# A change to a kernel

A Trainium2 kernel in raw Bass. Each change is traced through the code before it is run; then its result is given, and at the end why.

## The inputs

From the reference program:

~~~python
kernel_name = 'mk_macaron_d2_jaxref_r8_4e11c7'
~~~

The reference program's inputs, by name, type and shape:

~~~text
L0_attn_hidden_states: float32 [1, 1024, 512]
L0_attn_w_qkv: float32 [768, 512]
L0_attn_b_qkv: float32 [768]
L0_attn_w_dense: float32 [512, 512]
L0_attn_b_dense: float32 [512]
L0_ffn_gate_w: float32 [16, 512]
L0_ffn_bias: float32 [16]
L0_ffn_Wg: float32 [16, 256, 512]
L0_ffn_Wu: float32 [16, 256, 512]
L0_ffn_Wd: float32 [16, 512, 256]
L0_ffn_Sg: float32 [256, 512]
L0_ffn_Su: float32 [256, 512]
L0_ffn_Sd: float32 [512, 256]
L1_attn_Wqkv: float32 [512, 384]
L1_attn_bqkv: float32 [384]
L1_attn_Wo: float32 [128, 512]
L1_attn_bo: float32 [512]
L1_ffn_up: float32 [16, 32, 128]
L1_ffn_down: float32 [16, 128, 32]
L1_ffn_perm: int32 [512]
~~~

## The kernel

This version passes the check below. Parts that the changes do not touch are left out, as marked.

~~~python
from contextlib import ExitStack
import concourse.bass as bass
from concourse import mybir
ALU = mybir.AluOpType
ACT = mybir.ActivationFunctionType
AX = mybir.AxisListType
F32 = mybir.dt.float32
F32R = mybir.dt.float32r
BF16 = mybir.dt.bfloat16
I32 = mybir.dt.int32
U32 = mybir.dt.uint32
P = 128
S = 1024
H = 512
T = S // P
KT = H // P
CH = 512
NCH = S // CH
EPS = 1e-5
E = 16
# ... lines 21 to 34 left out
ROUTE_COLS = 2 * T - 1 + TOPK + E
# ... lines 36 to 53 left out
    def load_x(self, sp, rows, more=None):
# ... lines 55 to 112 left out
    def __init__(self, sem, name="norm"):
# ... lines 114 to 145 left out
def some(count):
    return not isinstance(count, int) or count > 0
def moe_layer(m, name):
# ... lines 149 to 151 left out
    with ExitStack() as ctx:
        def sb(what, shape, dt=F32):
            return ctx.enter_context(nc.sbuf_tensor(f"{name}_{what}", shape, dt))
        def sem(what):
            return m.semaphore(f"{name}_{what}")
# ... lines 157 to 174 left out
        with ExitStack() as part:
            def sb(what, shape, dt=F32):
                return part.enter_context(nc.sbuf_tensor(f"{name}_{what}", shape, dt))
            def pb(what, shape, dt=F32):
                return part.enter_context(nc.psum_tensor(f"{name}_{what}", shape, dt))
# ... lines 180 to 188 left out
            consts = sb("consts", [P, ROUTE_COLS])
# ... lines 190 to 196 left out
            mask = sb("mask", [P, T, E], BF16)
# ... lines 198 to 201 left out
            before = sb("before", [P, P], BF16)
# ... lines 203 to 206 left out
            first = sb("first", [P, E])
# ... lines 208 to 512 left out
def routed_blocks(m, name, sem, xn_rows, acc_rows, raw, raw_in, load_raw, down_w,
                  silu, z, zt_hi, zt_lo, token_of, expert_of, raw_at, first_of):
    nc = m.nc
    with ExitStack() as ctx:
        def sb(what, shape, dt=F32):
            return ctx.enter_context(nc.sbuf_tensor(f"{name}_{what}", shape, dt))
        def pb(what, shape, dt=F32):
            return ctx.enter_context(nc.psum_tensor(f"{name}_{what}", shape, dt))
# ... lines 521 to 643 left out
        def _(act):
            def step(b, c):
# ... lines 646 to 671 left out
                if there(b + 2):
# ... lines 673 to 675 left out
                    ks, tokens = halves(s)
# ... lines 677 to 684 left out
        def _(dve):
            def step(b, c):
# ... lines 687 to 703 left out
                if there(b + 2):
                    ks, tokens = halves(s)
# ... lines 706 to 714 left out
def butterfly_layer(m, name, out):
# ... lines 716 to 718 left out
    TC = CH // P
    with ExitStack() as ctx:
        def sb(what, shape, dt=F32):
            return ctx.enter_context(nc.sbuf_tensor(f"{name}_{what}", shape, dt))
        def pb(what, shape, dt=F32):
            return ctx.enter_context(nc.psum_tensor(f"{name}_{what}", shape, dt))
        def sem(what):
            return m.semaphore(f"{name}_{what}")
# ... lines 727 to 754 left out
        def _(sp):
            sp.dma_start(perm_row_i[:, :], m.dram["perm"].rearrange("(a h) -> a h", a=1).broadcast_to([P, H])).then_inc(perm_in, 16)
            sp.dma_start(perm_col_i[:, :], m.dram["perm_col"]).then_inc(perm_in, 16)
            sp.dma_start(index_row[:, :], m.dram["index_row"].rearrange("(a h) -> a h", a=1).broadcast_to([P, H])).then_inc(perm_in, 16)
            sp.dma_start(index_col[:, :], m.dram["index_col"]).then_inc(perm_in, 16)
            sp.dma_start(up[:, :, :], m.dram["up"]).then_inc(w_in, 16)
            sp.dma_start(down[:, :, :], m.dram["down"]).then_inc(w_in, 16)
# ... lines 762 to 778 left out
        def _(pe):
# ... lines 780 to 789 left out
            def outputs(n):
# ... lines 791 to 793 left out
                pe.wait_ge(d_lo_done, (t // TC + 1) * KT)
# ... lines 795 to 833 left out
        def _(act):
            for t in range(T):
                hi_tile(m, act, nm, dn[t % 2], t)
            for u in range(UNITS + 1):
# ... lines 838 to 843 left out
                if u >= 1:
                    c, j = divmod(u - 1, KT)
                    act.wait_ge(dn_done, u)
                    nc.scalar.copy(d_hi[:, j, c * CH:(c + 1) * CH], dn[(u - 1) % 2][:, :]).then_inc(d_hi_done, 1)
        @block.vector
        def _(dve):
            def read(n):
# ... lines 851 to 854 left out
                else:
                    t = n - UNITS
                    nc.vector.scalar_tensor_tensor(out=m.x[:, t, :], in0=io[n % 2][:, :], scalar=0.5, in1=m.x[:, t, :],
                                                   op0=ALU.mult, op1=ALU.add).then_inc(io_read, 1)
# ... lines 859 to 868 left out
            for u in range(UNITS + 1):
# ... lines 870 to 872 left out
                if u >= 1:
                    c, j = divmod(u - 1, KT)
                    dve.wait_ge(d_hi_done, u)
                    nc.vector.tensor_tensor(d_lo[:, j, c * CH:(c + 1) * CH], dn[(u - 1) % 2][:, :],
                                            d_hi[:, j, c * CH:(c + 1) * CH].bitcast(F32), ALU.subtract).then_inc(d_lo_done, 1)
            for n in range(UNITS + TC, UNITS + T):
                read(n)
def full_attention_layer(m, name):
# ... lines 881 to 883 left out
    with ExitStack() as ctx:
        def sb(what, shape, dt=F32):
            return ctx.enter_context(nc.sbuf_tensor(f"{name}_{what}", shape, dt))
        def pb(what, shape, dt=F32):
            return ctx.enter_context(nc.psum_tensor(f"{name}_{what}", shape, dt))
        def sem(what):
            return m.semaphore(f"{name}_{what}")
# ... lines 891 to 903 left out
        top = sb("top", [P, T])
# ... lines 905 to 907 left out
        prob = [sb(f"prob{s}", [P, S]) for s in range(2)]
# ... lines 909 to 912 left out
        sc = [pb(f"sc{s}", [P, S]) for s in range(2)]
# ... lines 914 to 920 left out
        sc_done, top_done, bias_done, prob_done = sem("sc_done"), sem("top_done"), sem("bias_done"), sem("prob_done")
        pt_done, pt_hi_done, pt_lo_done = sem("pt_done"), sem("pt_hi_done"), sem("pt_lo_done")
        inv_done = sem("inv_done")
        TC = CH // P
# ... lines 925 to 927 left out
        def _(sp):
            sp.dma_start(w_raw[:, :, :], m.dram["w1_qkv"]).then_inc(w_in, 16)
            sp.dma_start(wo_raw[:, :], m.dram["w1_out"]).then_inc(w_in, 16)
            sp.dma_start(b_qkv[:, :], m.dram["b1_qkv"]).then_inc(b_in, 16)
            sp.dma_start(b_out[:, :], m.dram["b1_out"].rearrange("(a h) -> a h", a=1).broadcast_to([P, H])).then_inc(b_in, 16)
            m.clear_stale(sp)
        @block.gpsimd
        def _(pool):
            rstd_gpsimd(m, pool, nm)
            pool.wait_ge(w_half, 2)
            nc.gpsimd.tensor_tensor(w_lo[:, :, :], w_raw[:, :, :], w_hi[:, :, :].bitcast(F32), ALU.subtract).then_inc(w_ready, 1)
            nc.gpsimd.tensor_tensor(wo_lo[:, :], wo_raw[:, :], wo_hi[:, :].bitcast(F32), ALU.subtract).then_inc(w_ready, 1)
# ... lines 940 to 944 left out
        def _(pe):
# ... lines 946 to 956 left out
            def scores(t):
# ... lines 958 to 964 left out
                last.then_inc(sc_done, 1)
# ... lines 966 to 973 left out
            def attend(c):
                pe.wait_ge(pt_lo_done, NCH * TC * (c + 1))
# ... lines 976 to 1001 left out
        def _(act):
            for t in range(T):
                hi_tile(m, act, nm, sc[t % 2][:, 0:CH], t)
                if t == 1:
                    act.wait_ge(w_in, 32)
                    nc.scalar.copy(w_hi[:, :, :], w_raw[:, :, :]).then_inc(w_half, 1)
                if t == 2:
                    nc.scalar.copy(wo_hi[:, :], wo_raw[:, :]).then_inc(w_half, 1)
# ... lines 1010 to 1024 left out
            def upper(t):
                for c in range(NCH):
                    act.wait_ge(pt_done, NCH * t + c + 1)
                    nc.scalar.copy(pt_hi[:, c * TC:(c + 1) * TC, t * P:(t + 1) * P],
                                   pt[:, c * CH:(c + 1) * CH].rearrange("p (k c) -> p k c", k=TC)).then_inc(pt_hi_done, 1)
            act.wait_ge(vt_done, 1)
            nc.scalar.copy(v_hi[:, :], pt[:, :]).then_inc(v_hi_done, 1)
# ... lines 1032 to 1036 left out
            for c in range(NCH):
                act.wait_ge(pj_done, PROJ + c + 1)
                nc.scalar.copy(o_hi[:, c * CH:(c + 1) * CH], pj[c][:, :]).then_inc(o_hi_done, 1)
        @block.vector
        def _(dve):
            normalise_vector(m, dve, nm, lambda t: lo_tile(m, dve, nm, sc[t % 2][:, 0:CH], t))
            for u in range(2 * NCH):
# ... lines 1044 to 1046 left out
                nc.vector.scalar_tensor_tensor(out=qk_lo[a][:, cols], in0=pj[u % 2][:, :], scalar=b_qkv[:, a:a + 1],
                                               in1=qk_hi[a][:, cols].bitcast(F32), op0=ALU.add, op1=ALU.subtract).then_inc(qk_read, 1)
            def maximum(t):
                dve.wait_ge(sc_done, t + 1)
                nc.vector.tensor_reduce(top[:, t:t + 1], sc[t % 2][:, :], AX.X, ALU.max).then_inc(top_done, 1)
                dve.wait_ge(top_done, t + 1)
                nc.vector.tensor_scalar(bias[:, t:t + 1], top[:, t:t + 1], -SCALE, None, ALU.mult).then_inc(bias_done, 1)
            def lower(t):
                cols = slice(t * P, (t + 1) * P)
                for c in range(NCH):
                    dve.wait_ge(pt_hi_done, NCH * t + c + 1)
                    keys = slice(c * TC, (c + 1) * TC)
                    nc.vector.tensor_tensor(pt_lo[:, keys, cols], pt[:, c * CH:(c + 1) * CH].rearrange("p (k c) -> p k c", k=TC),
                                            pt_hi[:, keys, cols].bitcast(F32), ALU.subtract).then_inc(pt_lo_done, 1)
            maximum(0)
            dve.wait_ge(v_hi_done, 1)
            nc.vector.tensor_tensor(v_lo[:, :], pt[:, :], v_hi[:, :].bitcast(F32), ALU.subtract).then_inc(v_lo_done, 1)
# ... lines 1064 to 1069 left out
            for c in range(NCH):
                dve.wait_ge(o_hi_done, c + 1)
                cols = slice(c * CH, (c + 1) * CH)
                nc.vector.tensor_tensor(o_lo[:, cols], pj[c][:, :], o_hi[:, cols].bitcast(F32), ALU.subtract).then_inc(o_read, 1)
            dve.wait_ge(inv_done, 1)
            dve.wait_ge(x_biased, 1)
            for t in range(T):
                dve.wait_ge(pj_done, PROJ + NCH + t + 1)
                nc.vector.scalar_tensor_tensor(out=m.x[:, t, :], in0=pj[t % 2][:, :], scalar=inv_total[:, t:t + 1],
                                               in1=m.x[:, t, :], op0=ALU.mult, op1=ALU.add).then_inc(x_done, 1)
                next_stats(m, dve, x_done, t + 1, t)
def causal_attention_layer(m, name):
    nc = m.nc
    HD, KV, QPK = 16, 8, 4
# ... lines 1084 to 1086 left out
    Q_PART = (0, 0, 1, 0, 1, 2)
    K_PART = (0, 1, 0, 2, 1, 0)
    STACK = len(Q_PART) * HD
    MROWS = 3
    with ExitStack() as outer:
        def sem(what):
            return m.semaphore(f"{name}_{what}")
        parts_dram = nc.dram_tensor(f"{name}_parts", [3, QK_ROWS, S], BF16, kind="Internal").ap()
        v_all = outer.enter_context(nc.sbuf_tensor(f"{name}_v_all", [P, T, KV, 2 * HD], F32))
        ks = outer.enter_context(nc.sbuf_tensor(f"{name}_ks", [P, KV * S], BF16))
        with ExitStack() as ctx:
            def sb(what, shape, dt=F32):
                return ctx.enter_context(nc.sbuf_tensor(f"{name}_{what}", shape, dt))
            def pb(what, shape, dt=F32):
                return ctx.enter_context(nc.psum_tensor(f"{name}_{what}", shape, dt))
# ... lines 1102 to 1134 left out
            with nc.Block() as block:
                @block.sync
                def _(sp):
                    sp.dma_start(w_raw[:, :, :], m.dram["w_qkv"]).then_inc(w_in, 16)
                    sp.dma_start(swap_raw[:, :], m.dram["swap"]).then_inc(w_in, 16)
                    sp.dma_start(b_qkv[:, :], m.dram["b_qkv"]).then_inc(c_in, 16)
                    sp.dma_start(cos[:, :], m.dram["cos"]).then_inc(c_in, 16)
                    sp.dma_start(sin[:, :], m.dram["sin"]).then_inc(c_in, 16)
# ... lines 1143 to 1153 left out
                def _(pool):
                    rstd_gpsimd(m, pool, nm)
                    nc.gpsimd.memset(v_all[:, :, :, :], 0.0).then_inc(v_init, 1)
                    for k in range(KT):
                        pool.wait_ge(w_half, k + 1)
                        nc.gpsimd.tensor_tensor(w_lo[:, k, :], w_raw[:, k, :], w_hi[:, k, :].bitcast(F32),
                                                ALU.subtract).then_inc(w_ready, 1)
                    pool.wait_ge(v_init, 1)
                    nc.gpsimd.memset(v_all[:, :, :, HD:HD + 1], 1.0).then_inc(v_init, 1)
                    pool.wait_ge(v_init, 2)
                    nc.gpsimd.memset(ks[STACK:STACK + MROWS, :], 1.0).then_inc(v_init, 1)
                    pool.wait_ge(v_init, 3)
                    for n in range(UNITS + 3):
# ... lines 1167 to 1173 left out
                        if n - 2 in number:
# ... lines 1175 to 1178 left out
                            nc.gpsimd.tensor_tensor(rest[r % 2][:, :], turned[r % 2][:, :], part[r % NPB][:, 0, :],
                                                    ALU.subtract).then_inc(rest_done, 1)
                @block.tensor
                def _(pe):
# ... lines 1183 to 1187 left out
                    for n in range(UNITS + 1):
# ... lines 1189 to 1206 left out
                        elif n == V_UNITS[1]:
                            pe.wait_ge(v_read, NCH)
                            for t in range(T):
                                last = nc.tensor.transpose(xp[t * P // CH][:, t * P % CH:t * P % CH + P],
                                                           vt[:, t * P:(t + 1) * P], m.ident[:, :])
                            last.then_inc(vt_done, 1)
                @block.scalar
                def _(act):
                    for t in range(T):
                        hi_tile(m, act, nm, xp[t % 2], t)
                        if 1 <= t <= KT:
                            if t == 1:
                                act.wait_ge(w_in, 32)
                            nc.scalar.copy(w_hi[:, t - 1, :], w_raw[:, t - 1, :]).then_inc(w_half, 1)
                    nc.scalar.copy(swap[:, :], swap_raw[:, :]).then_inc(w_half, 1)
                    act.wait_ge(c_in, 48)
                    for n in range(UNITS + 4):
# ... lines 1224 to 1235 left out
                        if n - 2 in number:
# ... lines 1237 to 1240 left out
                            nc.scalar.copy(part[r % NPB][:, 0, :], turned[r % 2][:, :]).then_inc(p1_done, 1)
                        if n - 3 in number:
                            r = number[n - 3]
                            act.wait_ge(rest_done, r + 1)
                            nc.scalar.copy(part[r % NPB][:, 1, :], rest[r % 2][:, :]).then_inc(p2_done, 1)
                @block.vector
                def _(dve):
                    normalise_vector(m, dve, nm, lambda t: lo_tile(m, dve, nm, xp[t % 2], t))
                    dve.wait_ge(c_in, 48)
                    for n in range(UNITS + 4):
                        j, c = divmod(n, NCH)
                        cols = slice(c * CH, (c + 1) * CH)
                        if n in number:
                            r = number[n]
                            dve.wait_ge(hi_done, r + 1)
                            nc.vector.scalar_tensor_tensor(out=q_lo[r % 2][:, :], in0=pj[n % 2][:, :], scalar=b_qkv[:, j:j + 1],
                                                           in1=q_hi[r % 2][:, :].bitcast(F32), op0=ALU.add,
                                                           op1=ALU.subtract).then_inc(lo_done, 1)
                            if r >= 2:
                                dve.wait_ge(turned_done, r - 1)
                            nc.vector.scalar_tensor_tensor(out=with_cos[r % 2][:, :], in0=pj[n % 2][:, :],
                                                           scalar=b_qkv[:, j:j + 1], in1=cos[:, cols], op0=ALU.add,
                                                           op1=ALU.mult).then_inc(cos_done, 1)
                        if n - 1 in number:
# ... lines 1265 to 1267 left out
                            nc.vector.tensor_tensor(with_sin[r % 2][:, :], rot[r % 2][:, :], sin[:, c * CH:(c + 1) * CH],
                                                    ALU.mult).then_inc(sin_done, 1)
                        if n - 3 in number:
                            r = number[n - 3]
                            dve.wait_ge(p2_done, r + 1)
                            nc.vector.tensor_tensor(part[r % NPB][:, 2, :], rest[r % 2][:, :], part[r % NPB][:, 1, :],
                                                    ALU.subtract).then_inc(p3_done, 1)
                        if n == V_UNITS[1] + 1:
                            dve.wait_ge(vt_done, 1)
                            dve.wait_ge(v_init, 2)
                            for c in range(NCH):
                                nc.vector.tensor_copy(v_all[:, c * (CH // P):(c + 1) * (CH // P), :, 0:HD],
                                                      xp[c][:, :].rearrange("p (t g d) -> p t g d", t=CH // P, g=KV)).then_inc(v_done, 1)
        with ExitStack() as ctx:
            def sb(what, shape, dt=F32):
                return ctx.enter_context(nc.sbuf_tensor(f"{name}_{what}", shape, dt))
            def pb(what, shape, dt=F32):
                return ctx.enter_context(nc.psum_tensor(f"{name}_{what}", shape, dt))
            BANKS = 3
            QG = QPK * S
# ... lines 1288 to 1296 stand in the diff
            best = sb("best", [P, TC, QPK])
            neg = sb("neg", [P, TC, QPK])
            left = sb("left", [P, TC, QPK])
            neg_parts = [sb(f"neg_parts{h}", [P, TC, MROWS, QPK], BF16) for h in range(NCH)]
            neg_turned = [sb(f"neg_turned{h}", [MROWS * QPK, CH], BF16) for h in range(NCH)]
            prob = [sb(f"prob{s}", [P, QPK, CH]) for s in range(2)]
            out_t = sb("out_t", [P, CH])
            inv = sb("inv", [P, TC, QPK])
            sc = [pb(f"sc{s}", [P, CH]) for s in range(BANKS)]
            mx = [pb(f"mx{s}", [P, CH]) for s in range(BANKS)]
            po = pb("po", [P, CH])
            small = pb("small", [P, 2 * CH], BF16)
            small_f = small[:, :].bitcast(F32)
            c_in2, consts, stack_in, first_q_in = sem("c_in2"), sem("consts"), sem("stack_in"), sem("first_q_in")
            mx_done, mx_read, neg_chain, neg_done, neg_turn, neg_read = (
# ... lines 1312 to 1317 stand in the diff
            HALF0 = sum(t < TC for t, _, _ in MAX_UNITS)
            STEPS = [(0, kb) for kb in range(TC)] + [(1, half * TC + kb) for kb in range(TC) for half in range(2)]
            NS = len(STEPS)
# ... lines 1321 to 1326 stand in the diff
                def _(sp):
                    def load(g):
                        for a in range(len(Q_PART)):
                            rows = slice(a * HD, (a + 1) * HD)
                            sp.dma_start(ks[rows, bass.ds(g * S, S)],
                                         parts_dram[K_PART[a], bass.ds(g * HD, HD), :]).then_inc(stack_in, 16)
                            sp.dma_start(qs[rows, bass.ds(g * QG, QG)].rearrange("d (h s) -> d h s", h=QPK),
                                         parts_dram[Q_PART[a], bass.ds(g * (QPK * HD) + KV * HD, QPK * HD), :].rearrange(
                                             "(h d) s -> d h s", h=QPK)).then_inc(stack_in, 16)
                    for a in range(len(Q_PART)):
                        sp.dma_start(ks[a * HD:(a + 1) * HD, 0:S], parts_dram[K_PART[a], 0:HD, :]).then_inc(stack_in, 16)
                    with sp.Fori(1, KV) as g:
                        sp.wait_ge(stack_in, g * (16 * LOADS) - 16 * LOADS // 2)
# ... lines 1340 to 1345 stand in the diff
                            pool.dma_start(qs[STACK + a:STACK + a + 1, bass.ds(gn * QG, QG)].rearrange(
                                "a (h s) -> a h s", h=QPK)[:, :, h * CH:(h + 1) * CH],
                                neg_turned[h][a * QPK:(a + 1) * QPK, :]).then_inc(neg_in[h], 16)
                    def values(g):
# ... lines 1350 to 1365 stand in the diff
                        t, kc, h = MAX_UNITS[i]
                        mu = gn * NMU + i
                        if i == 0:
                            pe.wait_ge(stack_in, gn * (16 * LOADS) + 16 * LOADS // 2)
                            if isinstance(gn, int):
                                pe.wait_ge(first_q_in, 16 * LOADS // 2)
                        if some(mu - (BANKS - 1)):
                            pe.wait_ge(mx_read, mu - (BANKS - 1))
                        w = min(CH, (t + 1) * P - kc * CH)
                        diagonal = t * P < (kc + 1) * CH
                        at = gn * QG + (h * S + t * P)
                        last = nc.tensor.matmul(mx[i % BANKS][:, 0:w], qs[0:STACK, bass.ds(at, P)],
                                                ks[0:STACK, bass.ds(gn * S + kc * CH, w)], start=True, stop=not diagonal)
                        if diagonal:
                            last = nc.tensor.matmul(mx[i % BANKS][:, w - P:w], ident[:, :], mask_qk[:, :], start=False, stop=True)
                        last.then_inc(mx_done, 1)
                    def turn_maxima(gn, h):
                        pe.wait_ge(neg_done, gn * NCH + h + 1)
                        if not isinstance(gn, int) or gn * NCH + h >= 1:
                            pe.wait_ge(neg_read, gn * NCH + h)
                        for u in range(TC):
                            last = nc.tensor.transpose(small[0:MROWS * QPK, u * P:(u + 1) * P],
                                                       neg_parts[h][:, u, :, :].rearrange("p a h -> p (a h)"), ident[:, :])
                        last.then_inc(neg_turn, 1)
                    def scores(g, u, h):
# ... lines 1391 to 1407 stand in the diff
                            pe.wait_ge(po_read, g * NCH + (c + 1))
                        o = max(0, kb * P - c * CH)
                        for h in range(QPK):
                            last = nc.tensor.matmul(po[2 * HD * h:2 * HD * (h + 1), o:CH], v_now[:, kb, :],
                                                    prob[u % 2][:, h, o:CH], start=(kb == 0), stop=(kb == (c + 1) * TC - 1))
                        last.then_inc(pv_done, 1)
                    def turn_output(g, c):
                        pe.wait_ge(po_read, g * NCH + (c + 2))
                        for u in range(TC):
                            last = nc.tensor.transpose(small_f[:, u * P:(u + 1) * P], out_t[:, u * P:(u + 1) * P], m.ident[:, :])
                        last.then_inc(out_turn, 1)
                    def group(g, first, more):
                        for u in range(NS):
                            if u == 0 or u == C0:
                                pe.wait_ge(neg_in[STEPS[u][0]], g * (16 * MROWS) + 16 * MROWS)
                            for h in range(QPK):
                                scores(g, u, h)
                                if more:
                                    maximum(g + 1, UPS * u + h)
                                if h == 2 and u >= 1:
# ... lines 1428 to 1437 stand in the diff
                                pe.wait_ge(ctx_done, g * NCH + 1)
                                turn_maxima(g + 1, 0)
                            if u == C0 + 4:
                                if more:
                                    pe.wait_ge(neg_read, g * NCH + NCH + 1)
# ... lines 1443 to 1449 stand in the diff
                            turn_maxima(0, 0)
                    turn_maxima(0, 1)
                    group(0, True, True)
                    with pe.Fori(1, KV - 1) as g:
                        group(g, False, True)
                    group(KV - 1, False, False)
                    values(KV - 1, NS - 1)
                    pe.wait_ge(ctx_done, KV * NCH)
                    turn_output(KV - 1, 1)
                @block.scalar
                def _(act):
                    def read_maxima(gn, h):
                        act.wait_ge(neg_turn, gn * NCH + h + 1)
# ... lines 1463 to 1468 stand in the diff
                            o = max(0, kb * P - c * CH)
                            if some(g * NS + u):
                                act.wait_ge(pv_done, g * NS + u)
                            for h in range(QPK):
# ... lines 1473 to 1483 stand in the diff
                                          "(h d) s -> d h s", h=QPK)).then_inc(first_q_in, 16)
                    nc.scalar.activation(warm[:, :], m.ident[0:1, 0:1], ACT.Exp).then_inc(exp_done, BANKS)
                    for h in range(NCH):
                        read_maxima(0, h)
                    group(0, True, True)
# ... lines 1489 to 1531 stand in the diff
                        nc.vector.reciprocal(inv[:, :, :], o[:, :, :, HD]).then_inc(inv_done, 1)
                        dve.wait_ge(inv_done, g * NCH + c + 1)
                        nc.vector.tensor_tensor(m.xn[:, c * TC:(c + 1) * TC, bass.ds(g * (QPK * HD), QPK * HD)].rearrange(
                            "p t (h d) -> p t h d", h=QPK), o[:, :, :, 0:HD],
                            inv[:, :, :].unsqueeze(3).broadcast_to([P, TC, QPK, HD]), ALU.mult).then_inc(ctx_done, 1)
# ... lines 1537 to 1574 stand in the diff
                return ctx.enter_context(nc.sbuf_tensor(f"{name}_{what}", shape, dt))
            def pb(what, shape, dt=F32):
                return ctx.enter_context(nc.psum_tensor(f"{name}_{what}", shape, dt))
            wd_raw = sb("wd_raw", [P, KT, H])
            wd_hi = sb("wd_hi", [P, KT, H], F32R)
            wd_lo = sb("wd_lo", [P, KT, H], F32R)
            b_out = sb("b_out", [P, H])
            xp = [pb(f"xpd{s}", [P, CH]) for s in range(2)]
            yp = [pb(f"yp{s}", [P, CH]) for s in range(2)]
            cm = NormSems(sem, "ctx")
            wd_in, wd_half, wd_ready, x_biased, y_done, x_done = (
                sem("wd_in"), sem("wd_half"), sem("wd_ready"), sem("x_biased"), sem("y_done"), sem("x_done"))
            with nc.Block() as block:
                @block.sync
                def _(sp):
                    sp.dma_start(wd_raw[:, :, :], m.dram["w_dense"]).then_inc(wd_in, 16)
                    sp.dma_start(b_out[:, :], m.dram["b_dense"].rearrange("(a h) -> a h", a=1).broadcast_to([P, H])).then_inc(wd_in, 16)
                @block.gpsimd
                def _(pool):
                    pool.wait_ge(wd_half, 1)
                    nc.gpsimd.tensor_tensor(wd_lo[:, :, :], wd_raw[:, :, :], wd_hi[:, :, :].bitcast(F32),
                                            ALU.subtract).then_inc(wd_ready, 1)
# ... lines 1597 to 1611 left out
                def _(act):
# ... lines 1613 to 1615 left out
                    nc.scalar.copy(wd_hi[:, :, :], wd_raw[:, :, :]).then_inc(wd_half, 1)
# ... lines 1617 to 1627 left out
def program(nc, m_in, out, stages):
# ... lines 1629 to 1634 left out
    m.dram = m_in
    layers = {"moe": moe_layer, "causal": causal_attention_layer, "full": full_attention_layer}
    with ExitStack() as ctx:
        def sb(what, shape, dt=F32):
            return ctx.enter_context(nc.sbuf_tensor(what, shape, dt))
# ... lines 1640 to 1643 left out
        m.ident = sb("ident", [P, P])
# ... lines 1645 to 1654 left out
        with nc.Block() as block:
# ... lines 1656 to 1660 left out
            def _(sp):
                sp.dma_start(m.ident[:, :], m.dram["identity"]).then_inc(ident_in, 16)
                m.load_x(sp, m.dram["hidden"])
                sp.wait_ge(ident_in, 16)
        m.have_stats = False
        for n, stage in enumerate(stages):
# ... lines 1667 to 1673 left out
def layout(inputs):
    import numpy as np
    f = np.ascontiguousarray
    i = {k: np.asarray(v) for k, v in inputs.items()}
# ... lines 1678 to 1681 left out
    gate = np.concatenate([i["L0_ffn_Sg"][None], i["L0_ffn_Wg"]])
    up = np.concatenate([i["L0_ffn_Su"][None], i["L0_ffn_Wu"]])
    down = np.concatenate([i["L0_ffn_Sd"][None], i["L0_ffn_Wd"]])
    gu = np.concatenate([gate, up], axis=1).transpose(0, 2, 1)
    d["w_gu"] = f(gu.reshape(NE, KT, P, 2 * FI).transpose(0, 2, 1, 3).reshape(NE, P, GU_COLS))
    d["w_down"] = f(down.transpose(0, 2, 1).reshape(NE, IT, P, H).transpose(0, 2, 1, 3).reshape(NE, P, IT * H))
    router = np.zeros((H, P), np.float32)
# ... lines 1689 to 1694 left out
    w = np.concatenate([w[:, qpk].reshape(-1, H), w[:, :qpk].reshape(-1, H), w[:, qpk + 1].reshape(-1, H)])
    b = np.concatenate([b[:, qpk].reshape(-1), b[:, :qpk].reshape(-1), b[:, qpk + 1].reshape(-1)])
# ... lines 1697 to 1705 left out
    d["w1_out"] = f(i["L1_attn_Wo"])
    d["b1_qkv"] = f(i["L1_attn_bqkv"].reshape(-1, P).T)
    d["b1_out"] = f(i["L1_attn_bo"])
    d["identity"] = np.eye(P, dtype=np.float32)
    lower = (np.arange(E)[None, :] < np.arange(E)[:, None]).astype(np.float32)
    d["tie"] = f(np.broadcast_to(lower.reshape(1, -1), (P, E * E)))
    raw_at = np.arange(E) % RAW * W_COLS
    d["route"] = np.concatenate([P * np.arange(1, T), P * np.arange(T) - S, np.arange(TOPK),
                                 np.diff(raw_at, prepend=0)]).astype(np.float32)
    d["index_row"] = np.arange(H, dtype=np.float32)
    d["index_col"] = f(np.arange(H, dtype=np.float32).reshape(KT, P).T)
    inv_freq = np.float32(1) / np.power(np.float32(1e6), np.arange(0, hd, 2, dtype=np.float32) / np.float32(hd))
    angle = inv_freq.astype(np.float32)[:, None] * np.arange(S, dtype=np.float32)[None, :]
    d["cos"] = f(np.tile(np.cos(angle), (2 * P // hd, 1)).astype(np.float32))
    d["sin"] = f(np.tile(np.sin(angle), (2 * P // hd, 1)).astype(np.float32))
    swap = np.zeros((P, P), np.float32)
    for o in range(P):
        if o % hd < hd // 2:
            swap[o + hd // 2, o] = -1
        else:
# ... lines 1726 to 1732 stand in the diff
    import concourse.bacc as _bacc
    from concourse import mybir as _mybir
    from concourse.bass_utils import run_bass_kernel_spmd as _run
    nc = _bacc.Bacc("TRN2", target_bir_lowering=False, num_devices=1)
    arrays, aps = {}, {}
    for name, a in layout(inputs).items():
        arrays[f"in_{name}"] = a
        aps[name] = nc.dram_tensor(f"in_{name}", a.shape, _mybir.dt.from_np(a.dtype), kind="ExternalInput").ap()
    out = nc.dram_tensor("out", (S, H), _mybir.dt.from_np(_np.dtype("float32")), kind="ExternalOutput").ap()
    program(nc, aps, out, STAGES)
    r = _run(nc, [arrays], core_ids=[0])
    return r.results[0]["out"].reshape(1, S, H)
~~~

## The check

Each version is built for the chip and then run in the instruction-level simulator with its race detector on. The run must end, and the outputs must be finite and agree with the reference within bounds. A version can fail by a data race, a semaphore race, a deadlock, NaN or inf, wrong values, a read of memory that it has not written, or a refusal by the build. The simulator fills memory that was never written with NaN and refuses most reads of bytes that still belong to an earlier tile.

## Change 1, to the kernel above

~~~diff
--- before.py
+++ after.py
@@ -1288,9 +1288,8 @@
             TC = CH // P
             qs = sb("qs", [P, HEADS * S], BF16)
             v_now = sb("v_now", [P, T, 2 * HD])
-            masks = sb("masks", [P, 2, P])
+            later = sb("later", [P, P])
             mask_qk = sb("mask_qk", [P, P], BF16)
-            mask_kq = sb("mask_kq", [P, P], BF16)
             ident = sb("ident", [P, P], BF16)
             warm = sb("warm", [1, 1])
             top = sb("top", [P, NCH, T, QPK])
@@ -1312,6 +1311,7 @@
                 sem("mx_done"), sem("mx_read"), sem("neg_chain"), sem("neg_done"), sem("neg_turn"), sem("neg_read"))
             neg_in = [m.gpsimd_dma_semaphore(f"neg_in{h}", KV * MROWS * 16)[0] for h in range(NCH)]
             sc_done, exp_done, v_ready, pv_done = sem("sc_done"), sem("exp_done"), sem("v_ready"), sem("pv_done")
+            masked = sem("masked")
             po_read, out_turn, inv_done, ctx_done = sem("po_read"), sem("out_turn"), sem("inv_done"), sem("ctx_done")
             MAX_UNITS = [(t, kc, h) for t in range(T) for h in range(QPK) for kc in range(t * P // CH + 1)]
             NMU = len(MAX_UNITS)
@@ -1321,6 +1321,7 @@
             UPS = NMU // NS
             C0 = TC
             NEG_OPS = (4, 5)
+            DIAGONAL = [u for u, (c, kb) in enumerate(STEPS) if kb >= c * TC]
             LOADS = 2 * len(Q_PART)
             with nc.Block() as block:
                 @block.sync
@@ -1340,6 +1341,32 @@
                         load(g)
                 @block.gpsimd
                 def _(pool):
+                    def split_maxima(gn, h, units):
+                        base = gn * sum(NEG_OPS) + sum(NEG_OPS[:h])
+                        pool.wait_ge(mx_read, gn * NMU + units)
+                        k = 0
+                        source = top[:, 0, 0:TC, :]
+                        if h:
+                            nc.gpsimd.tensor_tensor(best[:, :, :], top[:, 0, TC:T, :], top[:, 1, TC:T, :], ALU.max).then_inc(neg_chain, 1)
+                            k += 1
+                            pool.wait_ge(neg_chain, base + k)
+                            source = best[:, :, :]
+                        nc.gpsimd.tensor_scalar(neg[:, :, :], source, -1.0, None, ALU.mult).then_inc(neg_chain, 1)
+                        k += 1
+                        pool.wait_ge(neg_chain, base + k)
+                        if some(gn * NCH + h - 1):
+                            pool.wait_ge(neg_turn, gn * NCH + h - 1)
+                        nc.gpsimd.tensor_copy(neg_parts[h][:, :, 0, :], neg[:, :, :]).then_inc(neg_chain, 1)
+                        k += 1
+                        pool.wait_ge(neg_chain, base + k)
+                        nc.gpsimd.tensor_tensor(left[:, :, :], neg[:, :, :], neg_parts[h][:, :, 0, :], ALU.subtract).then_inc(neg_chain, 1)
+                        k += 1
+                        pool.wait_ge(neg_chain, base + k)
+                        nc.gpsimd.tensor_copy(neg_parts[h][:, :, 1, :], left[:, :, :]).then_inc(neg_chain, 1)
+                        k += 1
+                        pool.wait_ge(neg_chain, base + k)
+                        nc.gpsimd.tensor_tensor(neg_parts[h][:, :, 2, :], left[:, :, :], neg_parts[h][:, :, 1, :],
+                                                ALU.subtract).then_inc(neg_done, 1)
                     def put_maxima(gn, h):
                         pool.wait_ge(neg_read, gn * NCH + h + 1)
                         for a in range(MROWS):
@@ -1350,16 +1377,33 @@
                         pool.wait_ge(pv_done, g * NS + 1)
                         nc.gpsimd.tensor_copy(v_now[:, :, :], v_all[:, :, bass.ds(g, 1), :].rearrange(
                             "p t a d -> p t (a d)")).then_inc(v_ready, 1)
-                    for h in range(NCH):
-                        put_maxima(0, h)
-                    values(0)
-                    put_maxima(1, 0)
+                    def mask(g, u):
+                        c, kb = STEPS[u]
+                        o = kb * P - c * CH
+                        pool.wait_ge(exp_done, g * (NS * QPK) + ((u + 1) * QPK + BANKS))
+                        nc.gpsimd.affine_select(prob[u % 2][:, :, o:o + P], prob[u % 2][:, :, o:o + P], [[0, QPK], [1, P]],
+                                                ALU.is_ge, 0.0, base=0, channel_multiplier=-1).then_inc(masked, 1)
+                    def group(g, first, more):
+                        if not first:
+                            split_maxima(g, 1, NMU)
+                        values(g)
+                        for u in range(NS):
+                            if u in DIAGONAL:
+                                mask(g, u)
+                            if u == 1 and not first:
+                                put_maxima(g, 1)
+                            if u == C0 - 1 and more:
+                                split_maxima(g + 1, 0, HALF0)
+                            if u == C0 + 2 and more:
+                                put_maxima(g + 1, 0)
+                    split_maxima(0, 0, HALF0)
+                    put_maxima(0, 0)
+                    split_maxima(0, 1, NMU)
+                    put_maxima(0, 1)
+                    group(0, True, True)
                     with pool.Fori(1, KV - 1) as g:
-                        values(g)
-                        put_maxima(g, 1)
-                        put_maxima(g + 1, 0)
-                    values(KV - 1)
-                    put_maxima(KV - 1, 1)
+                        group(g, False, True)
+                    group(KV - 1, False, False)
                 @block.tensor
                 def _(pe):
                     def maximum(gn, i):
@@ -1391,17 +1435,16 @@
                         c, kb = STEPS[u]
                         pe.wait_ge(exp_done, g * (NS * QPK) + (u * QPK + h + 1))
                         o = max(0, kb * P - c * CH)
-                        diagonal = kb * P >= c * CH
                         b = (u * QPK + h) % BANKS
-                        nc_last = nc.tensor.matmul(sc[b][:, o:CH], ks[0:STACK + MROWS, bass.ds(g * S + kb * P, P)],
-                                                   qs[0:STACK + MROWS, bass.ds(g * QG + (h * S + c * CH + o), CH - o)],
-                                                   start=True, stop=not diagonal)
-                        if diagonal:
-                            nc_last = nc.tensor.matmul(sc[b][:, o:o + P], ident[:, :], mask_kq[:, :], start=False, stop=True)
-                        nc_last.then_inc(sc_done, 1)
+                        nc.tensor.matmul(sc[b][:, o:CH], ks[0:STACK + MROWS, bass.ds(g * S + kb * P, P)],
+                                         qs[0:STACK + MROWS, bass.ds(g * QG + (h * S + c * CH + o), CH - o)],
+                                         start=True, stop=True).then_inc(sc_done, 1)
                     def values(g, u):
                         c, kb = STEPS[u]
-                        pe.wait_ge(exp_done, g * (NS * QPK) + ((u + 1) * QPK + BANKS))
+                        if u in DIAGONAL:
+                            pe.wait_ge(masked, g * len(DIAGONAL) + (DIAGONAL.index(u) + 1))
+                        else:
+                            pe.wait_ge(exp_done, g * (NS * QPK) + ((u + 1) * QPK + BANKS))
                         if u == 0:
                             pe.wait_ge(v_ready, g + 1)
                         if kb == 0:
@@ -1428,10 +1471,10 @@
                                     values(g, u - 1)
                                 elif h == 2 and not first:
                                     values(g - 1, NS - 1)
-                            if u == 0 and not first:
+                            if u == 1 and not first:
                                 pe.wait_ge(ctx_done, g * NCH)
                                 turn_maxima(g, 1)
-                            if u == 1 and not first:
+                            if u == 2 and not first:
                                 pe.wait_ge(neg_read, g * NCH + 2)
                                 turn_output(g - 1, 1)
                             if u == C0 + 1 and more:
@@ -1443,7 +1486,7 @@
                                 turn_output(g, 0)
                     pe.sem_inc(pv_done, 1)
                     pe.sem_inc(out_turn, 1)
-                    pe.wait_ge(consts, 3)
+                    pe.wait_ge(consts, 2)
                     for i in range(NMU):
                         maximum(0, i)
                         if i == HALF0 + 1:
@@ -1463,6 +1506,10 @@
                         if not isinstance(gn, int) or gn:
                             act.wait_ge(neg_in[h], gn * (16 * MROWS))
                         nc.scalar.copy(neg_turned[h][:, :], small[0:MROWS * QPK, 0:CH]).then_inc(neg_read, 1)
+                    def read_output(g, c):
+                        act.wait_ge(pv_done, g * NS + ((C0, NS)[c] + 1))
+                        act.wait_ge(out_turn, g * NCH + (c + 1))
+                        nc.scalar.copy(out_t[:, :], po[:, :]).then_inc(po_read, 1)
                     def group(g, first, more):
                         for u in range(NS):
                             c, kb = STEPS[u]
@@ -1473,11 +1520,15 @@
                                 act.wait_ge(sc_done, g * (NS * QPK) + (u * QPK + h + 1))
                                 nc.scalar.activation(prob[u % 2][:, h, o:CH], sc[(u * QPK + h) % BANKS][:, o:CH], ACT.Exp,
                                                      scale=SCALE).then_inc(exp_done, 1)
-                                if u == 1 and h == 0 and not first:
+                                if u == 2 and h == 0 and not first:
                                     read_maxima(g, 1)
+                            if u == 0 and not first:
+                                read_output(g - 1, 1)
+                            if u == C0:
+                                read_output(g, 0)
                             if u == C0 + 2 and more:
                                 read_maxima(g + 1, 0)
-                    act.dma_start(masks[:, :, :], m.dram["masks"]).then_inc(c_in2, 16)
+                    act.dma_start(later[:, :], m.dram["later"]).then_inc(c_in2, 16)
                     for a in range(len(Q_PART)):
                         act.dma_start(qs[a * HD:(a + 1) * HD, 0:QG].rearrange("d (h s) -> d h s", h=QPK),
                                       parts_dram[Q_PART[a], KV * HD:KV * HD + QPK * HD, :].rearrange(
@@ -1489,43 +1540,18 @@
                     with act.Fori(1, KV - 1) as g:
                         group(g, False, True)
                     group(KV - 1, False, False)
+                    read_output(KV - 1, 1)
                 @block.vector
                 def _(dve):
                     def maximum(gn, i):
                         t, kc, h = MAX_UNITS[i]
                         w = min(CH, (t + 1) * P - kc * CH)
+                        if i == 0 and some(gn):
+                            dve.wait_ge(neg_done, gn * NCH - 1)
+                        if i == HALF0 and some(gn):
+                            dve.wait_ge(neg_done, gn * NCH)
                         dve.wait_ge(mx_done, gn * NMU + (i + 1))
                         nc.vector.tensor_reduce(top[:, kc, t, h:h + 1], mx[i % BANKS][:, 0:w], AX.X, ALU.max).then_inc(mx_read, 1)
-                    def split_maxima(gn, h, units):
-                        base = gn * sum(NEG_OPS) + sum(NEG_OPS[:h])
-                        dve.wait_ge(mx_read, gn * NMU + units)
-                        k = 0
-                        source = top[:, 0, 0:TC, :]
-                        if h:
-                            nc.vector.tensor_tensor(best[:, :, :], top[:, 0, TC:T, :], top[:, 1, TC:T, :], ALU.max).then_inc(neg_chain, 1)
-                            k += 1
-                            dve.wait_ge(neg_chain, base + k)
-                            source = best[:, :, :]
-                        nc.vector.tensor_scalar(neg[:, :, :], source, -1.0, None, ALU.mult).then_inc(neg_chain, 1)
-                        k += 1
-                        dve.wait_ge(neg_chain, base + k)
-                        if some(gn * NCH + h - 1):
-                            dve.wait_ge(neg_turn, gn * NCH + h - 1)
-                        nc.vector.tensor_copy(neg_parts[h][:, :, 0, :], neg[:, :, :]).then_inc(neg_chain, 1)
-                        k += 1
-                        dve.wait_ge(neg_chain, base + k)
-                        nc.vector.tensor_tensor(left[:, :, :], neg[:, :, :], neg_parts[h][:, :, 0, :], ALU.subtract).then_inc(neg_chain, 1)
-                        k += 1
-                        dve.wait_ge(neg_chain, base + k)
-                        nc.vector.tensor_copy(neg_parts[h][:, :, 1, :], left[:, :, :]).then_inc(neg_chain, 1)
-                        k += 1
-                        dve.wait_ge(neg_chain, base + k)
-                        nc.vector.tensor_tensor(neg_parts[h][:, :, 2, :], left[:, :, :], neg_parts[h][:, :, 1, :],
-                                                ALU.subtract).then_inc(neg_done, 1)
-                    def read_output(g, c):
-                        dve.wait_ge(pv_done, g * NS + ((C0, NS)[c] + 1))
-                        dve.wait_ge(out_turn, g * NCH + (c + 1))
-                        nc.vector.tensor_copy(out_t[:, :], po[:, :]).then_inc(po_read, 1)
                     def normalise(g, c):
                         dve.wait_ge(out_turn, g * NCH + (c + 2))
                         o = small_f.rearrange("p (t h d) -> p t h d", t=TC, h=QPK)
@@ -1537,38 +1563,23 @@
                     def group(g, first, more):
                         for u in range(NS):
                             if more:
-                                for i in range(UPS - 1):
+                                for i in range(UPS):
                                     maximum(g + 1, UPS * u + i)
-                            if u == 0 and not first:
-                                read_output(g - 1, 1)
-                            if u == 2 and not first:
+                            if u == 3 and not first:
                                 normalise(g - 1, 1)
-                            if u == C0:
-                                read_output(g, 0)
-                            if more:
-                                maximum(g + 1, UPS * u + UPS - 1)
-                                if UPS * (u + 1) == HALF0:
-                                    split_maxima(g + 1, 0, HALF0)
                             if u == C0 + 5:
                                 normalise(g, 0)
-                        if more:
-                            split_maxima(g + 1, 1, NMU)
                     dve.sem_inc(po_read, 1)
                     dve.sem_inc(ctx_done, 1)
                     dve.wait_ge(c_in2, 16)
-                    nc.vector.tensor_copy(mask_qk[:, :], masks[:, 0, :]).then_inc(consts, 1)
-                    nc.vector.tensor_copy(mask_kq[:, :], masks[:, 1, :]).then_inc(consts, 1)
+                    nc.vector.tensor_copy(mask_qk[:, :], later[:, :]).then_inc(consts, 1)
                     nc.vector.tensor_copy(ident[:, :], m.ident[:, :]).then_inc(consts, 1)
                     for i in range(NMU):
                         maximum(0, i)
-                        if i + 1 == HALF0:
-                            split_maxima(0, 0, HALF0)
-                    split_maxima(0, 1, NMU)
                     group(0, True, True)
                     with dve.Fori(1, KV - 1) as g:
                         group(g, False, True)
                     group(KV - 1, False, False)
-                    read_output(KV - 1, 1)
                     normalise(KV - 1, 1)
         with ExitStack() as ctx:
             def sb(what, shape, dt=F32):
@@ -1726,7 +1737,7 @@
             swap[o - hd // 2, o] = 1
     d["swap"] = swap
     later = np.where(np.arange(P)[None, :] > np.arange(P)[:, None], np.float32(-1e30), np.float32(0))
-    d["masks"] = f(np.stack([later, later.T], axis=1).astype(np.float32))
+    d["later"] = f(later)
     return d
 def kernel(**inputs):
     import numpy as _np
~~~

### Trace

1. The diff, hunk by hunk.
 - Buffers: `masks [P,2,P]` and `mask_kq` go, and `later [P,P]` F32 arrives.
 - A semaphore `masked` is added.
 - A list `DIAGONAL` is added.
 - Pool gains `split_maxima` (`top`, `best`, `neg`, `left`, `neg_parts`; `neg_chain`, `neg_done`), `mask` (`prob`) and a `group`.
 - PE `scores` drops the diagonal mask matmul, and `values` waits on `masked` for diagonal steps.
 - PE moves `turn_maxima(g,1)` to u=1 and `turn_output(g-1,1)` to u=2, and waits `consts` 2.
 - ACT gains `read_output` (`po`, `out_t`, `po_read`), moves `read_maxima(g,1)` to u=2 and loads `later`.
 - DVE loses `split_maxima` and `read_output`, gains two `neg_done` waits, and moves `normalise(g-1,1)` to u=3.
 - `layout` writes `d["later"]`.

2. Constants. TC=4 and KV=8. STEPS is (0,0..3), then (1,0),(1,4),(1,1),(1,5),(1,2),(1,6),(1,3),(1,7), so NS=12. `MAX_UNITS` has 16+32=48 units, so HALF0=16, UPS=4 and C0=4. DIAGONAL is u=0,1,2,3,5,7,9,11, eight entries. DVE's `range(UPS)` covers four units per step, matching PE's `maximum(g + 1, UPS * u + h)`.

3. New names. `later` holds -1e30 where column > row, float32, shape [P,P]. It is loaded with `c_in2` +16, DVE waits 16, then copies it to `mask_qk`. This is the old `masks[:,0,:]`, so the causal maximum is unchanged. `consts` now receives two increments (`mask_qk`, `ident`), and PE waits 2. No printed line still uses `mask_kq`. SBUF use shrinks.

4. Does `affine_select` keep the right half? In `prob`, partitions are keys and columns are queries, since `ks` is the stationary operand. The value is j - p with `[[0, QPK], [1, P]]` and multiplier -1; `is_ge` keeps query >= key, else 0.0. For u=5, (1,4), o=0; for u=11, o=384 and o+P=512. Columns below o are never written and never read (`prob[..., o:CH]`). The operand is F32 in SBUF, so GpSimd can reach it.

5. Can the unmasked exponent blow up? Future keys on the diagonal block now go through Exp relative to the causal maximum. A positive difference is possible, but overflow needs a scaled gap near 88; with HD=16 and normalised inputs that is improbable. The input distribution is left out, so a small residue remains. The fill replaces the value rather than multiplying it, so a large finite value does no harm.

6. Is `prob` ordered among ACT, Pool and PE? `mask(g,u)` waits `exp_done` g*48+(u+1)*4+3; the 3 is the `warm` increment by BANKS. For g=0, u=0 that is 7, all four exps. PE waits `masked` g*8+index+1; for u=5 the index is 4, so 5. Pool increments exactly eight per group. ACT's overwrite at u+2 waits `pv_done` g*12+u+2, which with the initial 1 means `values(u)` completed, hence its mask too. Closed by `act.wait_ge(pv_done, g * NS + u)` taken at the new u.

7. `top`: DVE writes, Pool reads. `split_maxima(gn,0)` waits `mx_read` gn*48+16, exactly t<4. `split(gn,h)` is `neg_done` number 2gn+h+1. Before unit 0 of gn, DVE waits 2gn-1, which is split(gn-1,0); before unit 16 it waits 2gn, which is split(gn-1,1). Units 16..47 touch only t>=4, so they do not meet the read of split(gn,0). Both directions are covered.

8. Pool's own chain. `split` h=0 makes 4 `neg_chain` increments and h=1 makes 5, matching NEG_OPS, and each dependent op waits for the previous. The last op increments only `neg_done` and reads `left`: can the next split overwrite it early? Between any two splits stands a `put_maxima` waiting `neg_read`, which follows `neg_turn`, which follows `neg_done` of the earlier split. Reuse of `neg_parts[h]` waits `neg_turn` 2gn+h-1, the turn of (gn-1,h). The Trainium skill warns that consecutive Pool instructions do not synchronise the Q7 cores; these operands stay on their own partitions and the waits are present. All operands are SBUF, so the ban on PSUM for GpSimd holds.

9. `po_read` now has two incrementers: DVE's `dve.sem_inc(po_read, 1)` and ACT's copy. Can a wait be met by the wrong one? The first wait is `values(0,0)` for 1. ACT's first increment waits `pv_done` 5, so PE has passed that wait, so DVE's increment came first. The wait for 2 at u=4 needs both, and they are causally ordered. No ambiguity.

10. `read_output` on ACT. (g,0) waits `pv_done` g*12+5, `values(g,3)`, issued by PE at u=4, h=2. ACT reaches it after the exps of u=4. PE's `values(g,4)` waits `po_read` 2g+2 at u=5, so the `po` bank is not written during the copy. (g-1,1) waits `pv_done` g*12+1, `values(g-1,11)` at u=0, h=2; PE then waits `po_read` 2g+1 at u=1. Before overwriting `out_t`, ACT waits `out_turn` 2g for the preceding turn. Closed.

11. Middle group, g=3, as a possible deadlock.
 - Pool: split(3,1) needs `mx_read` 192, all done by DVE in group 2. `values(3)` needs `pv_done` 37, `values(2,11)`, which needs the mask at the end of Pool's group 2.
 - Pool does mask 0 and mask 1, then `put_maxima(3,1)` waits `neg_read` 8. ACT makes that after exp(2,0), which needs `values(3,0)` (masked 0 done) and `turn_maxima(3,1)` at PE u=1.
 - PE's u=2, h=2 `values(3,1)` needs only mask 1, already past. PE's end of u=2 waits `neg_read` 8, after exp(2,0), whose scores are already issued.
 - Pool mask 3, then split(4,0) needs `mx_read` 208. DVE makes it at u=3 before `normalise(2,1)`; PE's last such unit sits at u=3, after `values(3,2)`, and mask 2 precedes it.
 - Pool at u=6 waits `neg_read` 9, made by ACT after exp(6,3). PE's `values(3,5)` needs mask 5, which precedes. No cycle.

12. `small` bank. turn_maxima(g,1) waits `ctx_done` 2g (normalise(g-1,0)). turn_output(g-1,1) waits `neg_read` 2g+2. DVE reads it at u=3 after `out_turn` 2g+1. turn_maxima(g+1,0) at u=5 waits `ctx_done` 2g+1, that normalise. turn_output(g,0) at u=8 waits `neg_read` 2g+3. Each change of writer or reader is gated.

13. First and last groups. PE waits `neg_done` 1 at i=17, and Pool split(0,0) needs only 16 reads; split(0,1) needs 48 and follows `put_maxima(0,0)`, which needs ACT's `read_maxima(0,0)`. At the end, `values(7,11)` waits `masked` 64 = 8*8, ACT's `read_output(7,1)` waits `pv_done` 97, PE waits `ctx_done` 16 (normalise(7,0)), then `po_read` 17. All reach their values.

14. Weighing. No fault survives. The riskiest new access is Pool's in-place write of `prob` between ACT and PE, closed by `pe.wait_ge(masked, g * len(DIAGONAL) + (DIAGONAL.index(u) + 1))`. What remains is the unmasked Exp range and how the detector treats the two-engine `po_read`, which is causally ordered. The forecast is a pass.

Verdict before the run: it passes the check (chance of passing: 84 in 100).

### Result

The version was refused by the build.

~~~text
AssertionError: tensor_tensor on nc.gpsimd: max with in0 dt.float32, in1 dt.float32 and out dt.float32 has no Pool-engine datapath: with a floating-point out the Pool engine runs only pow, or add, subtract and mult on floating-point inputs (neuron-cc: NCC_IBIR766 "the Pool engine only supports pow/add/subtract/mult for float TensorTensor", or NCC_IXCG966 / NCC_IXCG083 when in0 is a 32- or 64-bit integer); use nc.vector.tensor_tensor
  line 1681, in program: layers[stage](m, f"{stage}{n}")
  line 1342, in causal_attention_layer: @block.gpsimd
  line 1401, in _: split_maxima(0, 1, NMU)
  line 1350, in split_maxima: nc.gpsimd.tensor_tensor(best[:, :, :], top[:, 0, TC:T, :], top[:, 1, TC:T, :], ALU.max).then_inc(neg_chain, 1)
~~~

## Trying a fix

The message says that `max` of two float32 inputs into a float32 output has no Pool datapath. It comes from `split_maxima(0, 1, NMU)`, whose `h` branch runs `nc.gpsimd.tensor_tensor(best[:, :, :], ..., ALU.max)`. The change moved that line from `nc.vector` with the rest of the split. `split_maxima(0, 0, HALF0)` was built first, so the other split operations were accepted; no other printed Pool operation takes `ALU.max`. A repair can form `best` on the Vector engine and signal Pool. The last unit of DVE's `maximum` is the place, since both halves of `top` are then complete. The signal needs its own semaphore: on `neg_chain` it could arrive before the four increments of split h=0 and satisfy their waits. `NEG_OPS` then becomes (4, 4).

~~~diff
--- before.py
+++ after.py
@@ -1312,5 +1312,5 @@
             neg_in = [m.gpsimd_dma_semaphore(f"neg_in{h}", KV * MROWS * 16)[0] for h in range(NCH)]
             sc_done, exp_done, v_ready, pv_done = sem("sc_done"), sem("exp_done"), sem("v_ready"), sem("pv_done")
-            masked = sem("masked")
+            masked, best_done = sem("masked"), sem("best_done")
             po_read, out_turn, inv_done, ctx_done = sem("po_read"), sem("out_turn"), sem("inv_done"), sem("ctx_done")
             MAX_UNITS = [(t, kc, h) for t in range(T) for h in range(QPK) for kc in range(t * P // CH + 1)]
@@ -1321,5 +1321,5 @@
             UPS = NMU // NS
             C0 = TC
-            NEG_OPS = (4, 5)
+            NEG_OPS = (4, 4)
             DIAGONAL = [u for u, (c, kb) in enumerate(STEPS) if kb >= c * TC]
             LOADS = 2 * len(Q_PART)
@@ -1348,7 +1348,5 @@
                         source = top[:, 0, 0:TC, :]
                         if h:
-                            nc.gpsimd.tensor_tensor(best[:, :, :], top[:, 0, TC:T, :], top[:, 1, TC:T, :], ALU.max).then_inc(neg_chain, 1)
-                            k += 1
-                            pool.wait_ge(neg_chain, base + k)
+                            pool.wait_ge(best_done, gn + 1)
                             source = best[:, :, :]
                         nc.gpsimd.tensor_scalar(neg[:, :, :], source, -1.0, None, ALU.mult).then_inc(neg_chain, 1)
@@ -1553,4 +1551,7 @@
                         dve.wait_ge(mx_done, gn * NMU + (i + 1))
                         nc.vector.tensor_reduce(top[:, kc, t, h:h + 1], mx[i % BANKS][:, 0:w], AX.X, ALU.max).then_inc(mx_read, 1)
+                        if i == NMU - 1:
+                            dve.wait_ge(mx_read, gn * NMU + NMU)
+                            nc.vector.tensor_tensor(best[:, :, :], top[:, 0, TC:T, :], top[:, 1, TC:T, :], ALU.max).then_inc(best_done, 1)
                     def normalise(g, c):
                         dve.wait_ge(out_turn, g * NCH + (c + 2))
~~~

The Vector engine forms `best` after its own 48 reads per group, and Pool waits for `best_done` gn+1. Rewriting `best` or the later rows of `top` is safe because DVE already waited for `neg_done` 2gn before unit 16. Four chain increments per split match (4, 4). The new risks are one more semaphore and a fault that the build had not reached, chiefly `affine_select` or the unmasked Exp. A pass is more likely than not. Chance of passing: 77 in 100.

The patched version failed with a data race.

~~~text
PsumBankConflict: PSUM bank conflict (core 0): PE WRITE(causal1_small) and the earlier DVE READ(causal1_small) both use PSUM bank 7, partitions 0-31, and nothing orders them: the earlier instruction is DVE instruction #901 and engine PE is only synchronized with DVE instructions through #899. Two engines may not access one 2048-byte PSUM bank within the same 32-partition quadrant at the same time, reads included and whether or not their bytes overlap (here partitions 0-127 on DVE and 0-127 on PE): the bank is one single-ported RAM per partition and the hardware does not arbitrate. On trn2 the NEFF runs to completion and NRT reports TRAINIUM_NC_ERROR_TYPE_PSUM_COLLISION (NRT_EXEC_COMPLETED_WITH_ERR, code 1004), a colliding read can return corrupted data and a colliding Activation or DVE write is mostly dropped; measured for every pairing of a PE write, an Activation read or write and a DVE read or write in one block, clean across quadrants and across banks. Order the two with a semaphore wait, or put them on different banks. (neuron-cc's scheduler fences such pairs, in a pass concours
~~~

### A second try, on top of the first

The refusal of `max` is gone, and a fault that it hid shows. The message names PE writing `small` while DVE instruction #901, which only `normalise` can be here, still reads it; PE is synchronized only through #899. With `more` true, `turn_maxima(g + 1, 0)` follows a wait for `ctx_done` 2g+1, that is `normalise(g - 1, 1)`. The last group skips both that and the `neg_read` wait, so at u=8 `turn_output(7, 0)` waits only `po_read` 16. Before the change DVE's `read_output(7, 0)` made that count, after `normalise(6, 1)` in DVE's order; now ACT makes it, and nothing orders the read. Step 12 overlooked this case. The repair is a wait for `ctx_done` g * NCH + 1 when `more` is false; the final `turn_output(7, 1)` already waits 16.

~~~diff
--- before.py
+++ after.py
@@ -1482,4 +1482,6 @@
                                 if more:
                                     pe.wait_ge(neg_read, g * NCH + NCH + 1)
+                                else:
+                                    pe.wait_ge(ctx_done, g * NCH + 1)
                                 turn_output(g, 0)
                     pe.sem_inc(pv_done, 1)
~~~

In group 7 PE now waits for `ctx_done` 15, made by `normalise(6, 1)` at DVE's u=3. That needs `turn_output(6, 1)`, which PE issued at u=2, so no cycle forms. Later increments come from the same DVE order, after the counted ones. The other writes of `small` are gated in every group. What remains is a later value fault from the unmasked Exp or an order lost elsewhere in the move to ACT; a pass is likely. Chance of passing: 87 in 100.

The patched version passed the check.

The two runs test the mends in turn: with the first alone the refusal was gone and the bank conflict showed, and the one added wait is all that separates that version from the one that passed. The patched version was not run on a chip. The patch cures both faults, but one `max` stays on DVE. "it could arrive before the four increments" is false: PE waits for `neg_done` of split h=0 before DVE's last unit can run, so `neg_chain` would have served. The second wait could also stand directly before `turn_output(g, 0)` in every group.

## Why change 1 failed

The refusal decides the first fault: with a floating-point output, a Pool `tensor_tensor` runs only pow, add, subtract and mult. In the passing kernel the same max stood on DVE, and the engine alone protected it.

The second rule is that two engines may not use one PSUM bank in the same quadrant unordered. There DVE's program order between `normalise` and `read_output` protected `small`, through `po_read`.

On a chip. The build refuses this version, so no program exists and nothing reaches a chip.

The trace in hindsight. Step 8 stopped short at "All operands are SBUF, so the ban on PSUM for GpSimd holds." That sentence is true, and so are the step's waits and its count of five, but the step never asked whether Pool runs each ALU operation that DVE ran. The added line prints `ALU.max` on `nc.gpsimd` with F32 tensors, which was enough to ask. The Trainium skill's GPSIMD page advises VectorE for elementwise max on grounds of speed; the restriction itself comes from the message.

Step 12's "Each change of writer or reader is gated" is false for the last group, as the first try's run showed. The step cites `neg_read` 2g+3 for `turn_output(g,0)`, a wait that stands under `if more:`. Asking what each gate becomes when `more` is false, and which engine now makes `po_read`, would have found it. Step 14's "No fault survives" falls with both.

To carry over. When a `tensor_tensor` moves from VectorE to GpSimd, check its ALU operation and dtypes against what Pool accepts, not only its memories and waits: float max is refused. Check too which orderings the old engine's program order gave, in the first and last group separately.
